# A change to a kernel

A Trainium2 kernel in Tile. Each change is traced through the code before it is run; then its result is given, and at the end why.

## The inputs

From the reference program:

~~~python
kernel_name = 'mk_cond_resid_d2_seqx_r4_6b2098'
_drawn_inputs = setup_inputs
def setup_inputs(seed: int=0):
    np.random.seed(seed)
    _w = jnp.asarray
    def _rec_inputs():
        import jax
        import jax.numpy as jnp
        _rk = jax.random.key(seed)
        x = -0.0003929 + 0.9999 * jax.random.normal(jax.random.fold_in(_rk, 1), (128, 64, 256), jnp.float32)
        _lenS = 64 - jax.random.randint(jax.random.fold_in(_rk, 7), (128,), 0, max(1, 64 // 4) + 1, jnp.int32)
        _lenS2 = 64 - jax.random.randint(jax.random.fold_in(_rk, 8), (128,), 0, max(1, 64 // 4) + 1, jnp.int32)
        itok_B_0_2 = jax.random.randint(jax.random.fold_in(_rk, 11), (128,), 0, 3, jnp.int32)
        condB_zX = jax.random.uniform(jax.random.fold_in(_rk, 12), (128,), jnp.float32, 0.0, 0.983423)
        condB_zY = jax.random.uniform(jax.random.fold_in(_rk, 13), (128,), jnp.float32, 0.0, 0.979075)
        condB_zR = jax.random.uniform(jax.random.fold_in(_rk, 14), (128,), jnp.float32, 0.0, 0.9968)
        return (x, itok_B_0_2, condB_zX, condB_zY, condB_zR)
    x, itok_B_0_2, condB_zX, condB_zY, condB_zR = _rec_inputs()
    def _L0_cond_setup():
        import jax, jax.numpy as jnp
        import numpy as np
        B, S, D, F, E = (8, 512, 256, 1024, 5)
        def _dense(x, wi_, wo_):
            return jax.nn.relu(x @ wi_) @ wo_
        key = jax.random.key(seed)
        ks = jax.random.split(key, 9)
        sc = 0.02
        return {'hidden_states': jax.random.normal(ks[0], (B, S, D), jnp.float32), 'type_label': jax.random.randint(ks[1], (B,), 0, E, jnp.int32), 'wi': jax.random.normal(ks[2], (E, D, F), jnp.float32) * sc, 'wo': jax.random.normal(ks[3], (E, F, D), jnp.float32) * sc, 'swi': jax.random.normal(ks[4], (2, D, F), jnp.float32) * sc, 'swo': jax.random.normal(ks[5], (2, F, D), jnp.float32) * sc, 'g1': jax.random.normal(ks[6], (3 * D, D), jnp.float32) * sc, 'g2': jax.random.normal(ks[7], (D, 3), jnp.float32) * sc}
    _L0_cond_all = _L0_cond_setup()
    _L0_cond_in = {k: v for k, v in _L0_cond_all.items() if k in ('wi', 'wo', 'swi', 'swo', 'g1', 'g2')}
    del _L0_cond_all
    def _L1_cond_setup():
        import jax, jax.numpy as jnp
        import numpy as np
        key = jax.random.key(seed)
        k1, k2, k3, k4 = jax.random.split(key, 4)
        B, H, W = (64, 256, 256)
        return {'y': jax.random.uniform(k1, (B, H, W), dtype=jnp.float32), 'zX': jax.random.uniform(k2, (B, 1), dtype=jnp.float32), 'zY': jax.random.uniform(k3, (B, 1), dtype=jnp.float32), 'zR': jax.random.uniform(k4, (B, 1), dtype=jnp.float32), 'dx': 1, 'dy': 1}
    _L1_cond_all = _L1_cond_setup()
    _L1_cond_in = {k: v for k, v in _L1_cond_all.items() if k in ()}
    del _L1_cond_all
    return {'x': x, 'itok_B_0_2': itok_B_0_2, 'condB_zX': condB_zX, 'condB_zY': condB_zY, 'condB_zR': condB_zR, 'L0_cond_wi': _L0_cond_in['wi'], 'L0_cond_wo': _L0_cond_in['wo'], 'L0_cond_swi': _L0_cond_in['swi'], 'L0_cond_swo': _L0_cond_in['swo'], 'L0_cond_g1': _L0_cond_in['g1'], 'L0_cond_g2': _L0_cond_in['g2']}
def setup_inputs(seed=0):
    import zlib
    import numpy as np
    out = dict(_drawn_inputs(seed))
    spreads = {}
    factors = {'L0_cond_g1': 8.0, 'L0_cond_g2': 8.0}
    for name, (base, spread) in spreads.items():
        noise = np.random.default_rng([zlib.crc32(name.encode()), seed]).standard_normal(out[name].shape)
        drawn = base * np.exp(spread * noise) if base else spread * noise
        out[name] = jnp.asarray(drawn.astype(out[name].dtype))
    for name, factor in factors.items():
        out[name] = (out[name] * factor).astype(out[name].dtype)
    return out
~~~

## The kernel

This version passes the check below.

~~~python
from contextlib import ExitStack
import concourse.bass as bass
import concourse.tile as tile
from concourse import mybir
from concourse._compat import with_exitstack
from concourse.masks import make_identity
F32 = mybir.dt.float32
F32R = mybir.dt.float32r
I32 = mybir.dt.int32
AF = mybir.ActivationFunctionType
ALU = mybir.AluOpType
AX = mybir.AxisListType
SP = mybir.EngineType.SP
P = 128
B, S, D, F = 128, 64, 256, 1024
NE = 5
NF = F // P
NB = 4
NG = B // NB + NE - 1
NSLOT = NG * NB
NSURE = B // NB + 1
ST = 4
NT = S // ST
LAG = 2
@with_exitstack
def cond_resid_kernel(ctx: ExitStack, tc: tile.TileContext, xg, xs, xn, itok, z, we, ws, g1, g2, out):
    nc = tc.nc
    const = ctx.enter_context(tc.tile_pool(name="const", bufs=1))
    wpool = ctx.enter_context(tc.tile_pool(name="wpool", bufs=1))
    pool4 = ctx.enter_context(tc.tile_pool(name="pool4", bufs=18))
    pool2 = ctx.enter_context(tc.tile_pool(name="pool2", bufs=8))
    hpool = ctx.enter_context(tc.tile_pool(name="hpool", bufs=4))
    opool = ctx.enter_context(tc.tile_pool(name="opool", bufs=2))
    pup = ctx.enter_context(tc.tile_pool(name="pup", bufs=3, space=bass.MemoryType.PSUM))
    pacc = ctx.enter_context(tc.tile_pool(name="pacc", bufs=4, space=bass.MemoryType.PSUM))
    pms = ctx.enter_context(tc.tile_pool(name="pms", bufs=1, space=bass.MemoryType.PSUM))
    dram = ctx.enter_context(tc.tile_pool(name="dram", bufs=1, space=bass.MemoryType.DRAM))
    eo_d = dram.tile([NSLOT * NT, ST * D], F32, name="eo_d")
    wsp = [[wpool.tile([P, 2, 512], F32R, name=f"ws{e}_{f}") for f in range(NF)] for e in range(2)]
    wsr = {}
    def load_ws(e, f, eng):
        r = pool2.tile([P, 512], F32, tag="t2", name=f"wsr{e}_{f}")
        eng.dma_start(r, ws[e, :, f, :])
        wsr[e, f] = r
    def split(dst_hi, dst_lo, src, lo_eng):
        nc.scalar.activation(dst_hi, src, AF.Copy)
        lo_eng.tensor_tensor(dst_lo, src, dst_hi.bitcast(F32), ALU.subtract)
    def split_ws(e, f):
        r = wsr.pop((e, f))
        split(wsp[e][f][:, 0, :], wsp[e][f][:, 1, :], r, nc.vector)
    xsraw, xsp = {}, {}
    def load_xs(t):
        r = pool4.tile([P, 2, ST * B], F32, tag="t4", name=f"xsr{t}")
        for k in range(2):
            nc.sync.dma_start(r[:, k, :], xs[t, :, k, :])
        xsraw[t] = r
        xsp[t] = (
            pool4.tile([P, 2, ST * B], F32R, tag="t4", name=f"xsh{t}"),
            pool4.tile([P, 2, ST * B], F32R, tag="t4", name=f"xsl{t}"),
        )
    def split_xs(t, k, lo_eng):
        hi, lo = xsp[t]
        split(hi[:, k, :], lo[:, k, :], xsraw[t][:, k, :], lo_eng)
    load_xs(0)
    for f in range(4):
        load_ws(0, f, nc.scalar)
    it_i = const.tile([P, 1], I32, name="it_i")
    nc.gpsimd.dma_start(it_i, itok)
    zt = const.tile([P, 3], F32, name="zt")
    nc.gpsimd.dma_start(zt, z)
    split_xs(0, 0, nc.vector)
    split_ws(0, 0)
    split_xs(0, 1, nc.vector)
    split_ws(0, 1)
    g1t = opool.tile([P, 6, D], F32, tag="yb", bufs=3, name="g1t")
    g2t = const.tile([P, 2, 3], F32, name="g2t")
    ident = const.tile([P, P], F32, name="ident")
    tab = const.tile([1, NG, 8], I32, name="tab")
    gidx = const.tile([P, NT], I32, name="gidx")
    def order_batches():
        make_identity(nc, ident)
        tri = const.tile([P, P], F32, name="tri")
        nc.gpsimd.memset(tri, 1.0)
        nc.gpsimd.affine_select(
            out=tri, in_=tri, compare_op=ALU.is_gt, fill=0.0, base=0, pattern=[[1, P]], channel_multiplier=-1
        )
        ones = const.tile([P, P], F32, name="ones")
        nc.gpsimd.memset(ones, 1.0)
        io_i = const.tile([P, NSLOT], I32, name="io_i")
        nc.gpsimd.iota(io_i, pattern=[[1, NSLOT]], base=0, channel_multiplier=0)
        io = const.tile([P, NSLOT], F32, name="io")
        nc.vector.tensor_copy(io, io_i)
        bc_i = const.tile([P, 1], I32, name="bc_i")
        nc.gpsimd.iota(bc_i, pattern=[[0, 1]], base=0, channel_multiplier=1)
        bc = const.tile([P, 1], F32, name="bc")
        nc.vector.tensor_copy(bc, bc_i)
        it = const.tile([P, 1], F32, name="it")
        nc.vector.tensor_copy(it, it_i)
        nc.vector.tensor_scalar(it, it, 0.0, float(NE - 1), ALU.max, ALU.min)
        oh = const.tile([P, NE], F32, name="oh")
        nc.vector.tensor_scalar(oh, io[:, :NE], it, None, ALU.is_equal)
        pm = pms.tile([P, 512], F32, tag="ms", name="pm_cnt")
        nc.tensor.matmul(pm[:, 0:NE], lhsT=tri, rhs=oh, start=True, stop=True)
        rank = const.tile([P, NE], F32, name="rank")
        nc.vector.tensor_copy(rank, pm[:, 0:NE])
        pm2 = pms.tile([P, 512], F32, tag="ms", name="pm_tot")
        nc.tensor.matmul(pm2[:, 0:NE], lhsT=ones, rhs=oh, start=True, stop=True)
        cnt = const.tile([P, NE], I32, name="cnt")
        nc.vector.tensor_scalar(cnt, pm2[:, 0:NE], float(NB - 1), None, ALU.add)
        nc.vector.tensor_scalar(cnt, cnt, -NB, None, ALU.bitwise_and)
        pad = const.tile([P, NE], F32, name="pad")
        nc.vector.tensor_copy(pad, cnt)
        base = const.tile([P, NE], F32, name="base")
        nc.vector.memset(base, 0.0)
        for e in range(1, NE):
            nc.vector.tensor_add(base[:, e : e + 1], base[:, e - 1 : e], pad[:, e - 1 : e])
        nc.vector.tensor_add(rank, rank, base)
        nc.vector.tensor_mul(rank, rank, oh)
        slot = const.tile([P, 1], F32, name="slot")
        nc.vector.tensor_reduce(slot, rank, AX.X, ALU.add)
        gf = const.tile([P, NT], F32, name="gf")
        slot16 = const.tile([P, 1], F32, name="slot16")
        nc.vector.tensor_scalar(slot16, slot, float(NT), None, ALU.mult)
        nc.vector.tensor_scalar(gf, io[:, :NT], slot16, None, ALU.add)
        nc.vector.tensor_copy(gidx, gf)
        own = const.tile([P, NSLOT], F32, name="own")
        nc.vector.tensor_scalar(own, io, slot, None, ALU.is_equal)
        pm3 = pms.tile([P, 512], F32, tag="ms", name="pm_perm")
        nc.tensor.matmul(pm3[0:1, 0:NSLOT], lhsT=bc, rhs=own, start=True, stop=True)
        nc.vector.memset(tab, 0)
        nc.vector.tensor_copy(tab[:, :, 0:NB], pm3[0:1, 0:NSLOT].rearrange("p (g j) -> p g j", j=NB))
        ge = const.tile([1, NG], F32, name="ge")
        gt = const.tile([1, NG], F32, name="gt")
        first = io[0:1, :].rearrange("p (g j) -> p g j", j=NB)[:, :, 0:1].rearrange("p g j -> p (g j)")
        nc.vector.tensor_scalar(ge, first, base[0:1, 1:2], None, ALU.is_ge)
        for e in range(2, NE):
            nc.vector.tensor_scalar(gt, first, base[0:1, e : e + 1], None, ALU.is_ge)
            nc.vector.tensor_add(ge, ge, gt)
        nc.vector.tensor_copy(tab[:, :, NB : NB + 1].rearrange("p g j -> p (g j)"), ge)
        nc.vector.tensor_add(tab[:, 0, NB + 1 : NB + 2], base[0:1, NE - 1 : NE], pad[0:1, NE - 1 : NE])
    def clear_spare():
        zero = pool4.tile([P, ST * D], F32, tag="t4", name="zero")
        nc.vector.memset(zero, 0.0)
        r0, r1 = NSURE * NB * NT, NSLOT * NT
        for r in range(r0, r1, P):
            n = min(P, r1 - r)
            nc.sync.dma_start(eo_d[r : r + n, :], zero[:n, :])
    graw, gw, gxr, gx = {}, {}, {}, {}
    def load_group(g):
        skip = "the table's entries are bounded on the chip"
        _, vals = nc.values_load_multi_w_load_instructions(
            tab[0:1, g, 0:NB], engines=(SP,), min_val=0, max_val=B - 1, skip_runtime_bounds_check_because=skip
        )
        ev = nc.values_load(
            tab[0:1, g, NB : NB + 1], engines=(SP,), min_val=0, max_val=NE - 1, skip_runtime_bounds_check_because=skip
        )
        xr = pool2.tile([P, NB, 2 * S], F32, tag="t2", name=f"gxr{g}")
        for j in range(NB):
            nc.sync.dma_start(xr[:, j, :], xg[bass.ds(vals[j], 1), :, :].rearrange("o p k -> p (o k)"))
        gxr[g] = xr
        for h in range(NF // 2):
            r = pool4.tile([P, 2, 512], F32, tag="t4", name=f"gwr{g}_{h}")
            nc.sync.dma_start(r, we[bass.ds(ev, 1), :, 2 * h : 2 * h + 2, :].rearrange("o p f c -> p (o f) c"))
            graw[g, h] = r
    def split_group_x(g):
        hi = pool2.tile([P, 2, NB, S], F32R, tag="t2", name=f"gxh{g}")
        lo = pool2.tile([P, 2, NB, S], F32R, tag="t2", name=f"gxl{g}")
        src = gxr.pop(g).rearrange("p j (k s) -> p k j s", k=2)
        nc.scalar.activation(hi, src, AF.Copy)
        nc.gpsimd.tensor_tensor(lo, src, hi.bitcast(F32), ALU.subtract)
        gx[g] = (hi.rearrange("p k j s -> p k (j s)"), lo.rearrange("p k j s -> p k (j s)"))
    def split_group_w(g, f):
        w = pool4.tile([P, 2, 512], F32R, tag="t4", name=f"gw{g}_{f}")
        split(w[:, 0, :], w[:, 1, :], graw[g, f // 2][:, f % 2, :], nc.vector)
        gw[g, f] = w
    xnat, eot, yb = {}, {}, {}
    sh = [const.tile([P, ST, D], F32, name=f"sh{e}") for e in range(2)]
    wgt = const.tile([P, 3], F32, name="wgt")
    cz = const.tile([P, 2], F32, name="cz")
    def load_out(t):
        xnat[t] = pool4.tile([P, ST, D], F32, tag="t4", name=f"xn{t}")
        nc.sync.dma_start(xnat[t], xn[:, t * ST : (t + 1) * ST, :])
        eot[t] = pool4.tile([P, ST * D], F32, tag="t4", name=f"eo{t}")
        nc.gpsimd.indirect_dma_start(
            out=eot[t],
            out_offset=None,
            in_=eo_d[:, :],
            in_offset=bass.IndirectOffsetOnAxis(ap=gidx[:, t : t + 1], axis=0),
        )
    def gate():
        giT = pool4.tile([P, 6, P], F32, tag="t4", name="giT")
        srcs = [eot[0][:, 0:D], sh[0][:, 0, :], sh[1][:, 0, :]]
        for i in range(6):
            pt = pms.tile([P, 512], F32, tag="ms", name=f"pt{i}")
            nc.tensor.transpose(pt[:, 0:P], srcs[i // 2][:, (i % 2) * P : (i % 2 + 1) * P], ident)
            nc.vector.tensor_copy(giT[:, i, :], pt[:, 0:P])
        gh = const.tile([P, 2, P], F32, name="gh")
        for m in range(2):
            ph = pms.tile([P, 512], F32, tag="ms", name=f"pgh{m}")
            for i in range(6):
                nc.tensor.matmul(
                    ph[:, 0:P], lhsT=g1t[:, i, m * P : (m + 1) * P], rhs=giT[:, i, :], start=(i == 0), stop=(i == 5)
                )
            nc.vector.tensor_scalar(gh[:, m, :], ph[:, 0:P], 0.0, None, ALU.max)
        pl = pms.tile([P, 512], F32, tag="ms", name="pl")
        for m in range(2):
            nc.tensor.matmul(pl[:, 0:3], lhsT=gh[:, m, :], rhs=g2t[:, m, :], start=(m == 0), stop=(m == 1))
        nmx = const.tile([P, 1], F32, name="nmx")
        lg = const.tile([P, 3], F32, name="lg")
        nc.vector.tensor_copy(lg, pl[:, 0:3])
        nc.vector.tensor_reduce(nmx, lg, AX.X, ALU.max)
        nc.vector.tensor_scalar(nmx, nmx, -1.0, None, ALU.mult)
        nc.scalar.activation(lg, lg, AF.Exp, bias=nmx)
        sm = const.tile([P, 1], F32, name="sm")
        nc.vector.tensor_reduce(sm, lg, AX.X, ALU.add)
        nc.vector.reciprocal(sm, sm)
        nc.vector.tensor_scalar(wgt, lg, sm, None, ALU.mult)
        nc.vector.tensor_add(cz[:, 0:1], zt[:, 0:1], zt[:, 1:2])
        nc.vector.tensor_scalar(cz[:, 0:1], cz[:, 0:1], -2.0, 1.0, ALU.mult, ALU.add)
        nc.vector.tensor_add(cz[:, 0:1], cz[:, 0:1], zt[:, 2:3])
        nc.vector.tensor_scalar(cz[:, 1:2], zt[:, 2:3], -1.0, None, ALU.mult)
    def start_y(t):
        y = opool.tile([P, ST + 2, D], F32, tag="yb", bufs=3, name=f"yb{t}")
        yb[t] = y
        nc.vector.scalar_tensor_tensor(
            y[:, 2:, :].rearrange("p s d -> p (s d)"),
            eot.pop(t),
            wgt[:, 0:1],
            xnat.pop(t).rearrange("p s d -> p (s d)"),
            ALU.mult,
            ALU.add,
        )
        if t > 0:
            nc.scalar.activation(y[:, 0:2, :], yb[t - 1][:, ST : ST + 2, :], AF.Copy)
    def diffuse(t, r0, n, mirror=False):
        y = yb[t]
        c = y[:, r0 : r0 + n, :]
        a = pool4.tile([P, ST, D], F32, tag="t4", name=f"la{t}_{r0}")
        nc.gpsimd.tensor_tensor(a[:, :n, 1 : D - 1], c[:, :, 0 : D - 2], c[:, :, 2:D], ALU.add)
        nc.gpsimd.tensor_scalar(a[:, :n, 0 : D : D - 1], c[:, :, 1 : D - 1 : D - 3], 2.0, None, ALU.mult)
        b = pool4.tile([P, ST, D], F32, tag="t4", name=f"lb{t}_{r0}")
        below = y[:, r0 - 1 : r0 - 1 + n, :] if mirror else y[:, r0 + 1 : r0 + 1 + n, :]
        nc.gpsimd.tensor_tensor(b[:, :n, :], y[:, r0 - 1 : r0 - 1 + n, :], below, ALU.add)
        q = pool4.tile([P, ST, D], F32, tag="t4", name=f"lq{t}_{r0}")
        nc.scalar.activation(q[:, :n, :], c, AF.Identity, bias=cz[:, 0:1], scale=cz[:, 1:2])
        nc.vector.tensor_mul(q[:, :n, :], q[:, :n, :], c)
        nc.vector.scalar_tensor_tensor(q[:, :n, :], a[:, :n, :], zt[:, 0:1], q[:, :n, :], ALU.mult, ALU.add)
        nc.vector.scalar_tensor_tensor(q[:, :n, :], b[:, :n, :], zt[:, 1:2], q[:, :n, :], ALU.mult, ALU.add)
        s0 = ST * t + r0 - 2
        nc.sync.dma_start(out[:, s0 : s0 + n, :], q[:, :n, :])
    def finish_y(t):
        if t == 0:
            nc.scalar.activation(yb[0][:, 1:2, :], yb[0][:, 3:4, :], AF.Copy)
            diffuse(0, 2, ST - 1)
        else:
            diffuse(t, 1, ST)
            yb.pop(t - 1, None)
        if t == NT - 1:
            diffuse(t, ST + 1, 1, mirror=True)
    items = [("S", 0, 0), ("S", 0, 1)] + [("E", g, 0) for g in range(NG)]
    items += [("S", t, e) for t in range(1, NT) for e in range(2)]
    n_sure, n_all = 2 + NSURE, 2 + NG
    hbuf, accs = {}, {}
    def up(n, f):
        kind, a, e = items[n]
        if kind == "S":
            w, (xh, xl), cols = wsp[e][f], xsp[a], ST * B
        else:
            w, (xh, xl), cols = gw[a, f], gx[a], NB * S
        ps = pup.tile([P, 512], F32, tag="up", name=f"up{n}_{f}")
        todo = [(k, wp, xx) for k in range(2) for wp, xx in ((0, xh), (0, xl), (1, xh))]
        for i, (k, wp, xx) in enumerate(todo):
            nc.tensor.matmul(
                ps[:, :cols],
                lhsT=w[:, wp, k * P : (k + 1) * P],
                rhs=xx[:, k, :],
                start=(i == 0),
                stop=(i == len(todo) - 1),
            )
        h = hpool.tile([P, 2, 512], F32R, tag="h", name=f"h{n}_{f}")
        nc.scalar.activation(h[:, 0, :cols], ps[:, :cols], AF.Relu)
        nc.vector.scalar_tensor_tensor(
            h[:, 1, :cols], ps[:, :cols], 0.0, h[:, 0, :cols].bitcast(F32), ALU.max, ALU.subtract
        )
        hbuf[n, f] = h
    def down(n, f):
        kind, a, e = items[n]
        w = wsp[e][f] if kind == "S" else gw.pop((a, f))
        m = ST if kind == "S" else NB * S // P
        h = hbuf.pop((n, f))
        if f == 0:
            accs[n] = [pacc.tile([P, 2, D], F32, tag="acc", name=f"acc{n}_{i}") for i in range(m)]
        for i in range(m):
            acc = accs[n][i]
            nc.tensor.matmul(
                acc, lhsT=h[:, 0, i * P : (i + 1) * P], rhs=w[:, :, 256:512], start=(f == 0), stop=False,
                skip_group_check=True,
            )
            nc.tensor.matmul(
                acc[:, 0, :], lhsT=h[:, 1, i * P : (i + 1) * P], rhs=w[:, 0, 256:512], start=False, stop=(f == NF - 1),
                skip_group_check=True,
            )
            if f == NF - 1:
                evacuate(n, i)
        if f == NF - 1:
            del accs[n]
    def evacuate(n, i):
        kind, a, e = items[n]
        acc = accs[n][i]
        if kind == "E":
            o = opool.tile([P, D], F32, tag="ge", bufs=3, name=f"ge{n}_{i}")
            nc.scalar.activation(o, acc[:, 0, :], AF.Copy)
            nc.vector.tensor_add(o, acc[:, 1, :], o)
            m = NB * S // P
            rows = eo_d.rearrange("r (s d) -> (r s) d", d=D)[(a * m + i) * P : (a * m + i + 1) * P, :]
            nc.sync.dma_start(rows, o)
        elif a == 0:
            o = sh[e][:, i, :]
            nc.scalar.activation(o, acc[:, 0, :], AF.Copy)
            nc.vector.tensor_add(o, acc[:, 1, :], o)
        else:
            o = yb[a][:, 2 + i, :]
            for half in range(2):
                nc.vector.scalar_tensor_tensor(o, acc[:, half, :], wgt[:, 1 + e : 2 + e], o, ALU.mult, ALU.add)
    def ahead(n, f):
        kind, a, e = items[n]
        nxt = None if n + 1 == len(items) else items[n_all] if n + 1 == n_sure else items[n + 1]
        if n_sure <= n < n_all:
            nxt = None
        if n == 0:
            if f == 0:
                order_batches()
            if f + 4 < NF:
                load_ws(0, f + 4, nc.sync)
            elif f == NF - 4:
                nc.sync.dma_start(g1t, g1)
                nc.sync.dma_start(g2t, g2)
            if f + 4 >= NF:
                load_ws(1, f + 4 - NF, nc.sync)
            if f + 2 < NF:
                split_ws(0, f + 2)
            else:
                split_ws(1, f + 2 - NF)
        if n == 1:
            if f == 0:
                for c in range(4, NF):
                    load_ws(1, c, nc.sync)
                load_group(0)
                clear_spare()
            if f + 2 < NF:
                split_ws(1, f + 2)
        if kind == "E":
            if f == 0:
                if a + 1 < NSURE:
                    load_group(a + 1)
                if a == NSURE - 2:
                    load_xs(1)
        if nxt and nxt[0] == "E":
            if f == 4:
                split_group_x(nxt[1])
            split_group_w(nxt[1], f)
        if nxt and nxt[0] == "S" and nxt[2] == 0 and f in (2, 4):
            split_xs(nxt[1], f // 2 - 1, nc.gpsimd)
        if kind == "S" and a > 0:
            if e == 0 and f == 0 and a + 1 < NT:
                load_xs(a + 1)
            if a == 1 and e == 0:
                if f == LAG:
                    load_out(0)
                    load_out(1)
                if f == NF - 3:
                    gate()
                if f == NF - 2:
                    start_y(0)
                    for i in range(2):
                        yy = yb[0][:, 2:, :]
                        nc.vector.scalar_tensor_tensor(yy, sh[i], wgt[:, 1 + i : 2 + i], yy, ALU.mult, ALU.add)
                    finish_y(0)
                    start_y(1)
            elif e == 0 and f == LAG + 2:
                start_y(a)
            if e == 0 and f == LAG + 3 and a + 1 < NT:
                load_out(a + 1)
    def stream(n0, n1):
        steps = [(n, f) for n in range(n0, n1) for f in range(NF)]
        for i in range(len(steps) + LAG):
            if i < len(steps):
                ahead(*steps[i])
                up(*steps[i])
            if i >= LAG:
                n, f = steps[i - LAG]
                down(n, f)
                kind, a, e = items[n]
                if kind == "S" and a > 0 and e == 1 and f == NF - 1:
                    finish_y(a)
    stream(0, n_sure)
    total = nc.values_load(
        tab[0:1, 0, NB + 1 : NB + 2], min_val=0, max_val=NSLOT,
        skip_runtime_bounds_check_because="the table's entries are bounded on the chip",
    )
    for g in range(NSURE, NG):
        with tc.If(total > g * NB):
            load_group(g)
            split_group_x(g)
            for f in range(NF):
                split_group_w(g, f)
            stream(2 + g, 3 + g)
    stream(n_all, len(items))
def kernel(x, itok_B_0_2, condB_zX, condB_zY, condB_zR, L0_cond_wi, L0_cond_wo, L0_cond_swi, L0_cond_swo, L0_cond_g1, L0_cond_g2):
    import concourse.bacc as bacc
    import numpy as np
    from concourse.bass_utils import run_bass_kernel_spmd
    x = np.asarray(x)
    def weights(wi, wo):
        wi, wo = np.asarray(wi), np.asarray(wo)
        e = wi.shape[0]
        a = wi.reshape(e, 2, P, NF, P).transpose(0, 2, 3, 1, 4).reshape(e, P, NF, 2 * P)
        b = wo.reshape(e, NF, P, D).transpose(0, 2, 1, 3)
        return np.ascontiguousarray(np.concatenate([a, b], axis=-1))
    arrays = {
        "xg": np.ascontiguousarray(x.reshape(B, S, 2, P).transpose(0, 3, 2, 1)).reshape(B, P, 2 * S),
        "xs": np.ascontiguousarray(x.reshape(B, NT, ST, 2, P).transpose(1, 4, 3, 2, 0)).reshape(NT, P, 2, ST * B),
        "xn": np.ascontiguousarray(x),
        "itok": np.ascontiguousarray(np.asarray(itok_B_0_2).reshape(B, 1)),
        "z": np.ascontiguousarray(np.stack([np.asarray(v) for v in (condB_zX, condB_zY, condB_zR)], axis=1)),
        "we": weights(L0_cond_wi, L0_cond_wo),
        "ws": weights(L0_cond_swi, L0_cond_swo),
        "g1": np.ascontiguousarray(np.asarray(L0_cond_g1).reshape(6, P, D).transpose(1, 0, 2)),
        "g2": np.ascontiguousarray(np.asarray(L0_cond_g2).reshape(2, P, 3).transpose(1, 0, 2)),
    }
    nc = bacc.Bacc("TRN2", target_bir_lowering=False, num_devices=1)
    args = [
        nc.dram_tensor(f"{n}_in", a.shape, mybir.dt.from_np(a.dtype), kind="ExternalInput").ap()
        for n, a in arrays.items()
    ]
    args.append(nc.dram_tensor("y_out", (B, S, D), F32, kind="ExternalOutput").ap())
    with tile.TileContext(nc) as tc:
        cond_resid_kernel(tc, *args)
    r = run_bass_kernel_spmd(nc, [{f"{n}_in": a for n, a in arrays.items()}], core_ids=[0])
    return r.results[0]["y_out"]
~~~

## The check

Each version is built for the chip and then run in the instruction-level simulator with its race detector on. The run must end, and the outputs must be finite and agree with the reference within bounds. A version can fail by a data race, a semaphore race, a deadlock, NaN or inf, wrong values, a read of memory that it has not written, or a refusal by the build. The simulator fills memory that was never written with NaN and refuses most reads of bytes that still belong to an earlier tile. Tile gives a tile its slot at its first write; tiles of one tag take their slots in the order in which the code first writes them, while other ready work may be reordered; a deadlock over slots is found when the kernel is built.

## Change 1, to the kernel above

~~~diff
--- before.py
+++ after.py
@@ -398,8 +398,8 @@
         tab[0:1, 0, NB + 1 : NB + 2], min_val=0, max_val=NSLOT,
         skip_runtime_bounds_check_because="the table's entries are bounded on the chip",
     )
-    for g in range(NSURE, NG):
-        with tc.If(total > g * NB):
+    with tc.If(total > NSURE * NB):
+        for g in range(NSURE, NG):
             load_group(g)
             split_group_x(g)
             for f in range(NF):
~~~

### Trace

1. The diff has one hunk.
 - Removed: `for g in range(NSURE, NG): with tc.If(total > g * NB):`, which gave three conditional blocks, one per spare group.
 - Added: `with tc.If(total > NSURE * NB):` around `for g in range(NSURE, NG):`, one block holding all spare groups.
 - Touched: tags t4, t2, h, up, acc and ge, DRAM rows of `eo_d`, and table entries of the spare groups. The group body is unchanged.

2. Constants. NG = 128/4 + 4 = 36, NSLOT = 144, NSURE = 33, so g runs over 33, 34, 35. The old thresholds were 132, 136 and 140; the new one is 132 for all three. The question is whether a needed group can now be skipped. Padded counts are multiples of 4, so any total above 136 or 140 is also above 132. Every group that ran before still runs, and only unneeded ones can be added.

3. Reachable totals. `randint(..., 0, 3)` gives three labels. Each adds at most 3 of padding, and the sum is a multiple of 4, so total is 128, 132 or 136. At 128 and 132 the block is skipped, as before. At 136 group 33 ran before; now 34 and 35 run too, and their inputs need a check.

4. Are the table entries of groups 34 and 35 defined? At total 136, slots 136..143 have no owner. `own` is zero in those columns, so `pm3` gives 0, and `tab[:, :, 0:NB]` holds 0 there. The loads read `xg[0]`, in bounds. For the expert, first = 136 or 140; base[1..4] are all at most 136 (base[3] = base[4] = 136), so `ge` = 4 = NE-1. `we` has five experts, so index 4 is legal. The results are finite.

5. Where do they write? Rows `(a * m + i) * P` with m = 2: g = 34 covers 8704..8959, g = 35 covers 8960..9215. `eo_d` viewed this way has 2304*4 = 9216 rows, so the last write ends exactly at the end. Do they hit a needed slot? Each group owns 256 rows = 4 slots of 64, so 34 owns slots 136..139 and 35 owns 140..143. `gidx` is slot*16 + t with slot at most 135, so no gather reads them. `clear_spare` zeroed DRAM rows 2112..2303 earlier; that write-after-write is within one tile tracked by Tile. If the block is skipped, the zeros remain and are likewise not needed by real slots (at most 131).

6. Slots of t4 (18 buffers). `load_xs(1)` was issued at a = 31 and split at n = 34, so xsh1 and xsl1 stay live across the block: 2. Group 33 writes 4 raw and 8 `gw` tiles: 14 held at most. Group 34 first writes 4 raw: 18 if nothing were freed, which fits. Then `gw34_0` needs a slot; gwr33_0..3 have only `split_group_w(33, f)` as readers, all earlier in code and waiting on nothing from group 34. Group 35 repeats this. No tile in a group is released by a later group's access, so no cycle appears.

7. Other tags. t2: three tiles per group, 9 over 8 slots; gxr33 is free after its two readers. h: 24 tiles through 4 slots, at LAG 2 at most three are outstanding. up: 3 banks, each read by the Relu and the DVE op before reuse. acc: 2 per group over 4 banks; group 35 reuses group 33's after `evacuate`. ge: 6 tiles over 3, freed by their output DMA. No growth in space.

8. Python state. `ahead` for n = 35, 36, 37 sets `nxt = None` through `n_sure <= n < n_all`; `a + 1 < NSURE` is false. So nothing loads or splits twice, and `gw.pop((a, f))` finds keys made just before. `xsp[1]` is first read after the block.

9. Registers and control. Each `load_group` loads five values on SP; now fifteen occur in one block, but each group's are used only by its own DMAs, and the unconditional stream holds 33 such loads in straight code. `total` is loaded once on all engines and now compared once. Do waits after the skipped block still balance? All semaphores are Tile's, including those of a skipped If; the block's internals are not printed, but the same construct with DMAs, PE, ACT, DVE and Pool work was already nested here, and no tile created inside is read outside except `eo_d`, which lives outside.

10. PSUM accumulation: in `down`, `start=(f == 0)` on the full [P,2,D] bank clears it, and the second matmul adds only to half 0. One group per bank, so added groups do not clear another's bits.

11. Weighing. No fault is found. The riskiest new access is the run of groups 34 and 35 at total 136; it is closed by `pm3` giving zero entries, `ge` capped at 4, and `gidx` never reaching slots 136 and above. Remaining doubt is slot scheduling inside the larger block. The forecast is a pass.

Verdict before the run: it passes the check (chance of passing: 92 in 100).

### Result

The version deadlocked.

~~~text
DeadlockException: Deadlock detected!
Tile gwr33_0_6379 (needed by I-6361, BassTileConditionalBlock from kernel.py::401) is waiting for a slot of tag 't4' of pool 'pool4' (bufs=18); only 2 of that tag's slots are held (by xsh1_6060, xsl1_6061), but this control-flow block can't start until as many are free as its body uses.
If the tiles on a line above must be live at the same time, raise bufs= for their tag or give some of them another tag.
  line 437, in kernel: with tile.TileContext(nc) as tc:
~~~

## Trying a fix

The message says the conditional block's first t4 tile, gwr33_0, waits: 18 buffers, 2 held by xsh1 and xsl1, so 16 are free, fewer than the body uses. `load_xs(1)` at a = NSURE - 2 and the two `split_xs` calls at n = 34 fill those tiles, whose first matmuls come only after the block. Formerly one group's 4 raw and 8 `gw` tiles, 12, fitted in 16. The merged `with tc.If(total > NSURE * NB):` holds 36 tiles, whose rotation likely takes all 18 slots. Step 6 let body tiles reuse slots but missed the demand at entry. The repair must leave t4 unheld at entry while retaining one block. More buffers cost space and may only enlarge the body's use, so loading and splitting tile 1 moves behind the block.

~~~diff
--- before.py
+++ after.py
@@ -325,6 +325,6 @@
     def ahead(n, f):
         kind, a, e = items[n]
-        nxt = None if n + 1 == len(items) else items[n_all] if n + 1 == n_sure else items[n + 1]
-        if n_sure <= n < n_all:
+        nxt = None if n + 1 == len(items) else items[n + 1]
+        if n_sure - 1 <= n < n_all:
             nxt = None
         if n == 0:
@@ -354,6 +354,4 @@
                 if a + 1 < NSURE:
                     load_group(a + 1)
-                if a == NSURE - 2:
-                    load_xs(1)
         if nxt and nxt[0] == "E":
             if f == 4:
@@ -406,4 +404,7 @@
                 split_group_w(g, f)
             stream(2 + g, 3 + g)
+    load_xs(1)
+    for k in range(2):
+        split_xs(1, k, nc.gpsimd)
     stream(n_all, len(items))
 def kernel(x, itok_B_0_2, condB_zX, condB_zY, condB_zR, L0_cond_wi, L0_cond_wo, L0_cond_swi, L0_cond_swo, L0_cond_g1, L0_cond_g2):
~~~

With `xsr1`, `xsh1` and `xsl1` first written after the block, no t4 tile outlives the first stream, so all 18 slots can be free at entry. The old body already rotated 8 h tiles through 4 slots, so the count should be of slots, not 36 tiles. No t2, h, up, acc or ge tile spans the entry either. Space is unchanged, and both splits precede the first `up` of tile 1. The remaining risk is slot accounting inside the larger body. Chance of passing: 86 in 100.

The patched version passed the check.

The pass confirms that starting the merged block with `xsr1`, `xsh1` and `xsl1` unwritten cures the deadlock; nothing was run on a chip. It does not show whether the body uses 17 or all 18 slots. "The repair must leave t4 unheld at entry" is too strong: a body of at most 16 `t4` tiles, like the old one of 12, would also meet the message's rule. The single block stays; loading and splitting tile 1 beside the last sure groups is given up.

## Why change 1 failed

The message gives the rule: a control-flow block starts only when as many slots of a tag are free as its body uses. A slot whose last reader has to come after the block cannot come free while the block waits; here the matmuls that read `xsh1` and `xsl1` write `up` tiles, which take their slots after the block's `up` tiles. Before the change, a block of one group wrote 12 `t4` tiles, and with the two held across it that made 14 of 18. The merged block writes 36; it waited with 16 slots free, so its body uses more than 16.

On a chip. The build stops while the instructions are being ordered, so no program exists and nothing reaches a chip.

On a chip. The build stops while the instructions are being ordered, so no program exists and nothing reaches a chip.

The trace in hindsight. Step 6 had the right figures: two tiles live across the block, "14 held at most", then "18 if nothing were freed, which fits". It went on tile by tile, letting `gw34_0` take a slot freed inside the body, and closed with "no cycle appears", which the message refutes. It did not ask what the block needs before it starts. The printed code gives the counts that should have raised the question, 36 `t4` tiles in one body against 18 - 2 free slots, though not how many slots the block reserves; the exact rule comes from the message.

Step 9 rested on the same construct being present already, yet the change tripled its content. Step 11 left "slot scheduling inside the larger block" as doubt but kept a chance of 92.

Step 8 also has a slip that did not cause the failure: `xsp[1]` is not first read after the block, since `split_xs` takes `hi, lo = xsp[t]` at n = 34 and the subtraction there reads `hi`. In the patched version that read does stand after the block. The totals in step 3, the table entries in step 4 and the row ranges in step 5 recount correctly.

To carry over. When a change enlarges the body of a control-flow block, as by merging blocks or moving a loop inside one, or leaves more tiles held across it, count per tag the tiles of the whole body and compare them with `bufs` minus the tiles written before the block and still used after it. Where the body's count is larger, reuse inside the body does not settle the matter: ask how many slots the body uses, and whether the held tiles can be written after the block or given another tag.
